# Ordering of the GpSimd mask-building stage for layer 1 attention: reuse of the shared mask buffer across row tiles

A Trainium2 kernel in raw Bass, reviewed for correctness before it was run.

## The reference

~~~python
import numpy as np
import jax
import jax.numpy as jnp
def _softmax(x, axis=-1):
    return jax.nn.softmax(x, axis=axis)
def _gelu(x):
    return jax.nn.gelu(x, approximate=True)
def _silu(x):
    return jax.nn.silu(x)
def _sigmoid(x):
    return jax.nn.sigmoid(x)
def _layernorm(x, axis=-1, eps=1e-05):
    m = jnp.mean(x, axis=axis, keepdims=True)
    v = jnp.var(x, axis=axis, keepdims=True)
    return (x - m) / jnp.sqrt(v + eps)
def _scatter_add(tgt, idx, src, axis=0):
    return tgt.at[idx].add(src)
def _segment_sum(src, seg, n):
    return jax.ops.segment_sum(src, seg, n)
kernel_name = 'mk_adj_resnorm_d2_adj_r2_55b89d'
def setup_inputs(seed: int=0):
    np.random.seed(seed)
    _w = jnp.asarray
    def _rec_inputs():
        import jax
        import jax.numpy as jnp
        _gk = jax.random.key(seed)
        x = -0.0001538 + 1 * jax.random.normal(jax.random.fold_in(_gk, 1), (8, 1024, 384), jnp.float32)
        _w = (1.0 + jnp.arange(1024, dtype=jnp.float32)) ** (-0.5)
        _w = _w / _w.mean()
        _pij = jnp.clip(0.00195312 * _w[:, None] * _w[None, :], 0.0, 1.0)
        _a = jax.random.uniform(jax.random.fold_in(_gk, 2), (8, 1024, 1024)) < _pij
        _a = jnp.logical_or(_a, jnp.swapaxes(_a, -1, -2))
        _a = jnp.logical_or(_a, jnp.eye(1024, dtype=bool))
        _af = _a.astype(jnp.float32)
        _af = _af * jax.random.uniform(jax.random.fold_in(_gk, 3), (8, 1024, 1024), jnp.float32, 0.05, 5.06092)
        adj = _af
        return (x, adj)
    x, adj = _rec_inputs()
    def _L0_gnn_setup():
        import jax, jax.numpy as jnp
        import numpy as np
        D_MODEL = 384
        NHEADS = 8
        D_FF = 1536
        B, N = (8, 512)
        EPS = 1e-06
        def _rmsnorm(x, alpha, gamma):
            x = x * jax.lax.rsqrt(jnp.mean(x * x, axis=-1, keepdims=True) + EPS)
            return alpha * x + gamma
        key = jax.random.key(seed)
        ks = jax.random.split(key, 10)
        d, f = (D_MODEL, D_FF)
        s = 1.0 / np.sqrt(d)
        inp = {'x': jax.random.normal(ks[0], (B, N, d), dtype=jnp.float32), 'attn_bias': jax.random.normal(ks[1], (B, N, N), dtype=jnp.float32), 'wq': jax.random.normal(ks[2], (d, d), dtype=jnp.float32) * s, 'bq': jnp.zeros((d,), jnp.float32), 'wk': jax.random.normal(ks[3], (d, d), dtype=jnp.float32) * s, 'bk': jnp.zeros((d,), jnp.float32), 'wv': jax.random.normal(ks[4], (d, d), dtype=jnp.float32) * s, 'bv': jnp.zeros((d,), jnp.float32), 'wo': jax.random.normal(ks[5], (d, d), dtype=jnp.float32) * s, 'bo': jnp.zeros((d,), jnp.float32), 'w1': jax.random.normal(ks[6], (d, f), dtype=jnp.float32) * s, 'b1': jnp.zeros((f,), jnp.float32), 'w2': jax.random.normal(ks[7], (f, d), dtype=jnp.float32) * (1.0 / np.sqrt(f)), 'b2': jnp.zeros((d,), jnp.float32), 'alpha1': jnp.ones((d,), jnp.float32), 'gamma1': jnp.ones((d,), jnp.float32), 'alpha2': jnp.ones((d,), jnp.float32), 'gamma2': jnp.ones((d,), jnp.float32)}
        return inp
    _L0_gnn_all = _L0_gnn_setup()
    _L0_gnn_in = {k: v for k, v in _L0_gnn_all.items() if k in ('wq', 'bq', 'wk', 'bk', 'wv', 'bv', 'wo', 'bo', 'w1', 'b1', 'w2', 'b2', 'alpha1', 'gamma1', 'alpha2', 'gamma2')}
    del _L0_gnn_all
    def _L1_gnn_setup():
        import jax, jax.numpy as jnp
        import numpy as np
        B, N, D, H = (8, 512, 384, 12)
        HD = D // H
        def _split_heads(x):
            b, n, _ = x.shape
            return x.reshape(b, n, H, HD).transpose(0, 2, 1, 3)
        key = jax.random.key(seed)
        ks = jax.random.split(key, 10)
        input_graph = jax.random.normal(ks[0], (B, N, D), dtype=jnp.float32)
        u = jax.random.uniform(ks[1], (B, N, N), dtype=jnp.float32)
        keep = jax.random.uniform(ks[2], (B, N, N)) < 0.15
        adj = jnp.where(keep, u, 0.0)
        s = 1.0 / np.sqrt(D)
        Wq = jax.random.normal(ks[3], (D, D), dtype=jnp.float32) * s
        bq = jnp.zeros((D,), dtype=jnp.float32)
        Wk = jax.random.normal(ks[4], (D, D), dtype=jnp.float32) * s
        bk = jnp.zeros((D,), dtype=jnp.float32)
        Wv = jax.random.normal(ks[5], (D, D), dtype=jnp.float32) * s
        bv = jnp.zeros((D,), dtype=jnp.float32)
        beta = jnp.asarray(0.1, dtype=jnp.float32)
        return {'input_graph': input_graph, 'adj': adj, 'Wq': Wq, 'bq': bq, 'Wk': Wk, 'bk': bk, 'Wv': Wv, 'bv': bv, 'beta': beta}
    _L1_gnn_all = _L1_gnn_setup()
    _L1_gnn_in = {k: v for k, v in _L1_gnn_all.items() if k in ('Wq', 'bq', 'Wk', 'bk', 'Wv', 'bv', 'beta')}
    del _L1_gnn_all
    return {'x': x, 'adj': adj, 'L0_gnn_wq': _L0_gnn_in['wq'], 'L0_gnn_bq': _L0_gnn_in['bq'], 'L0_gnn_wk': _L0_gnn_in['wk'], 'L0_gnn_bk': _L0_gnn_in['bk'], 'L0_gnn_wv': _L0_gnn_in['wv'], 'L0_gnn_bv': _L0_gnn_in['bv'], 'L0_gnn_wo': _L0_gnn_in['wo'], 'L0_gnn_bo': _L0_gnn_in['bo'], 'L0_gnn_w1': _L0_gnn_in['w1'], 'L0_gnn_b1': _L0_gnn_in['b1'], 'L0_gnn_w2': _L0_gnn_in['w2'], 'L0_gnn_b2': _L0_gnn_in['b2'], 'L0_gnn_alpha1': _L0_gnn_in['alpha1'], 'L0_gnn_gamma1': _L0_gnn_in['gamma1'], 'L0_gnn_alpha2': _L0_gnn_in['alpha2'], 'L0_gnn_gamma2': _L0_gnn_in['gamma2'], 'L1_gnn_Wq': _L1_gnn_in['Wq'], 'L1_gnn_bq': _L1_gnn_in['bq'], 'L1_gnn_Wk': _L1_gnn_in['Wk'], 'L1_gnn_bk': _L1_gnn_in['bk'], 'L1_gnn_Wv': _L1_gnn_in['Wv'], 'L1_gnn_bv': _L1_gnn_in['bv'], 'L1_gnn_beta': _L1_gnn_in['beta']}
def reference(x, adj, L0_gnn_wq, L0_gnn_bq, L0_gnn_wk, L0_gnn_bk, L0_gnn_wv, L0_gnn_bv, L0_gnn_wo, L0_gnn_bo, L0_gnn_w1, L0_gnn_b1, L0_gnn_w2, L0_gnn_b2, L0_gnn_alpha1, L0_gnn_gamma1, L0_gnn_alpha2, L0_gnn_gamma2, L1_gnn_Wq, L1_gnn_bq, L1_gnn_Wk, L1_gnn_bk, L1_gnn_Wv, L1_gnn_bv, L1_gnn_beta):
    import jax
    import jax.numpy as jnp
    def _L0_gnn_ref(x, attn_bias, wq, bq, wk, bk, wv, bv, wo, bo, w1, b1, w2, b2, alpha1, gamma1, alpha2, gamma2):
        import jax, jax.numpy as jnp
        import numpy as np
        D_MODEL = 384
        NHEADS = 8
        D_FF = 1536
        B, N = (8, 512)
        EPS = 1e-06
        def _rmsnorm(x, alpha, gamma):
            x = x * jax.lax.rsqrt(jnp.mean(x * x, axis=-1, keepdims=True) + EPS)
            return alpha * x + gamma
        b, n, d = x.shape
        h = NHEADS
        dh = d // h
        scaling = dh ** (-0.5)
        def split_heads(t):
            return t.reshape(b, n, h, dh).transpose(0, 2, 1, 3)
        q = split_heads(x @ wq + bq)
        k = split_heads(x @ wk + bk)
        v = split_heads(x @ wv + bv)
        scores = jnp.einsum('bhqd,bhkd->bhqk', q, k) * scaling
        scores = scores + attn_bias[:, None, :, :]
        attn = jax.nn.softmax(scores, axis=-1)
        ctx = jnp.einsum('bhij,bhjd->bhid', attn, v)
        ctx = ctx.transpose(0, 2, 1, 3).reshape(b, n, d)
        attn_out = ctx @ wo + bo
        x = _rmsnorm(x + attn_out, alpha1, gamma1)
        ff = jax.nn.silu(x @ w1 + b1) @ w2 + b2
        x = _rmsnorm(x + ff, alpha2, gamma2)
        return x
    def _L1_gnn_ref(input_graph, adj, Wq, bq, Wk, bk, Wv, bv, beta):
        import jax, jax.numpy as jnp
        import numpy as np
        B, N, D, H = (8, 512, 384, 12)
        HD = D // H
        def _split_heads(x):
            b, n, _ = x.shape
            return x.reshape(b, n, H, HD).transpose(0, 2, 1, 3)
        q = _split_heads(input_graph @ Wq + bq)
        k = _split_heads(input_graph @ Wk + bk)
        v = _split_heads(input_graph @ Wv + bv)
        scores = jnp.einsum('bhqd,bhkd->bhqk', q, k) / jnp.sqrt(jnp.asarray(HD, input_graph.dtype))
        adj_e = adj[:, None, :, :]
        scores = scores + beta * adj_e
        scores = jnp.where(adj_e > 0, scores, jnp.asarray(-9000000000000000.0, scores.dtype))
        probs = jax.nn.softmax(scores, axis=-1)
        out = jnp.einsum('bhqk,bhkd->bhqd', probs, v)
        return out.transpose(0, 2, 1, 3).reshape(input_graph.shape[0], input_graph.shape[1], D)
    x = _layernorm(x + _L0_gnn_ref(x, adj, L0_gnn_wq, L0_gnn_bq, L0_gnn_wk, L0_gnn_bk, L0_gnn_wv, L0_gnn_bv, L0_gnn_wo, L0_gnn_bo, L0_gnn_w1, L0_gnn_b1, L0_gnn_w2, L0_gnn_b2, L0_gnn_alpha1, L0_gnn_gamma1, L0_gnn_alpha2, L0_gnn_gamma2), axis=-1)
    x = _layernorm(x + _L1_gnn_ref(x, adj, L1_gnn_Wq, L1_gnn_bq, L1_gnn_Wk, L1_gnn_bk, L1_gnn_Wv, L1_gnn_bv, L1_gnn_beta), axis=-1)
    return x
_drawn_inputs = setup_inputs
def setup_inputs(seed=0):
    import zlib
    import numpy as np
    out = dict(_drawn_inputs(seed))
    spreads = {'L0_gnn_bq': (0.0, 0.8),
     'L0_gnn_bk': (0.0, 0.8),
     'L0_gnn_bv': (0.0, 0.1),
     'L0_gnn_bo': (0.0, 0.1),
     'L0_gnn_b1': (0.0, 0.29),
     'L0_gnn_b2': (0.0, 0.1),
     'L0_gnn_alpha1': (1.0, 0.2),
     'L0_gnn_gamma1': (1.0, 0.2),
     'L0_gnn_alpha2': (1.0, 0.2),
     'L0_gnn_gamma2': (1.0, 0.2),
     'L1_gnn_bq': (0.0, 0.287),
     'L1_gnn_bk': (0.0, 0.8),
     'L1_gnn_bv': (0.0, 0.1)}
    factors = {}
    for name, (base, spread) in spreads.items():
        noise = np.random.default_rng([zlib.crc32(name.encode()), seed]).standard_normal(out[name].shape)
        drawn = base * np.exp(spread * noise) if base else spread * noise
        out[name] = jnp.asarray(drawn.astype(out[name].dtype))
    for name, factor in factors.items():
        out[name] = (out[name] * factor).astype(out[name].dtype)
    return out
~~~

## The kernel before

This version failed with a data race:

~~~text
RaceCondition: Single-core race (core 0)
WRITE(maskt) without proper synchronization with prior op READ(maskt) which is Pool instruction #130, but this WRITE is only synchronized with Pool instructions through #129.
Prior Instruction I-938 :  PL TensorTensor wait:S[mask_step]>=R[Pool_tmp_704] out=[dt.float32@A_set:[[2048, 128], [1, 1024]]] in=[dt.float32@A_set:[[2048, 128], [1, 1024]], dt.float32@maskt_set:[[1024, 128], [1, 1024]]] op=AluOpType.add  update:S[mask_ready]++1
Current Instruction I-943 :  PL TensorScalarPtr out=[dt.float32@maskt_set:[[1024, 128], [1, 1024]]] in=[dt.float32@A_set+1024:[[2048, 128], [1, 1024]], 0, -9000000000000000] op0=AluOpType.is_le reverse0=False op1=AluOpType.mult reverse1=False apply_transpose=False is_tensor_scalar_addr=False is_scalar_tensor_tensor=False is_tensor_tensor_scan=False negate_second_output=False  update:S[mask_step]++1
~~~

Parts that the change does not touch are left out, as marked.

~~~python
from contextlib import ExitStack
import concourse.bass as bass
from concourse import mybir
F32 = mybir.dt.float32
F32R = mybir.dt.float32r
ALU = mybir.AluOpType
ACT = mybir.ActivationFunctionType
P = 128
B, N, D = 8, 1024, 384
FF = 1536
QT = N // P
KT = D // P
CH = 512
NC = N // CH
TPC = CH // P
FT = FF // P
HEADS = (8, 12)
HD = (D // HEADS[0], D // HEADS[1])
GROUP = (2, 4)
VCOL = (64, 32)
RMS_EPS, LN_EPS = 1e-6, 1e-5
MASKED = -9e15
BIG = 3.0e38
STEPS = [QT * h for h in HEADS]
STEP0 = [0, STEPS[0]]
NSTEP = sum(STEPS)
GROUPS = [STEPS[l] // GROUP[l] for l in (0, 1)]
GROUP0 = [0, GROUPS[0]]
NGROUP = sum(GROUPS)
QK = 2 * KT
UNITS = ([("x", k, 0) for k in range(KT)] + [("qk", u, 0) for u in range(2)] + [("v", t, 0) for t in range(TPC)]
         + [("x", k, 1) for k in range(KT)] + [("qk", u, 1) for u in range(2)]
         + [("qk", u, c) for u in range(2, QK) for c in range(NC)] + [("v", t, 1) for t in range(TPC, QT)])
PROJ = len(UNITS)
SPLIT = PROJ - QT
POOL_TILES = 4
TR = 2 * NC * KT
HU = NC * FT
ROOTS = 4 * QT
AHEAD = 3
TS = AHEAD + 1
PTS = 8
AS = 2
ADJ_USES = QT // AS
STAT_LAG, LN_LAG = 1, 3
# ... lines 46 to 62 left out
HELPED = 3
# ... lines 64 to 73 left out
def gnn_kernel(nc, x, adj, wq0, bq0, wk0, bk0, wv0, bv0, wo, bo, w1, b1, w2, b2, al1, ga1, al2, ga2,
               wq1, bq1, wk1, bk1, wv1, bv1, beta, out):
    with ExitStack() as ctx:
        def sb(name, shape, dt=F32, at=ctx):
            return at.enter_context(nc.sbuf_tensor(name, shape, dt))
        def sem(name):
            return ctx.enter_context(nc.semaphore(name))
        def dram(name, shape):
            return nc.dram_tensor(name, shape, F32, kind="Internal").ap()
# ... lines 83 to 86 left out
        X = sb("X", [P, QT, D])
        O = sb("O", [P, QT, D])
        V = sb("V", [P, QT, D])
# ... lines 90 to 99 left out
        OT = sb("OT", [P, 2, P])
# ... lines 101 to 109 left out
        PT = sb("PT", [P, PTS, QT, P], at=attn)
        T = sb("T", [P, TS, N], at=attn)
        sb("below_wqk", [P, P + P], at=attn)
        maskt = sb("maskt", [P, N], at=attn)
        A = sb("A", [P, AS, N], at=attn)
# ... lines 115 to 123 left out
        ps = ctx.enter_context(nc.psum_tensor("ps", [P, 8, CH], F32))
# ... lines 125 to 145 left out
        mask_step = sem("mask_step")
        mask_ready = sem("mask_ready")
        scores_ready = sem("scores_ready")
        sum_ready = sem("sum_ready")
# ... lines 150 to 190 left out
        PIECES = []
# ... lines 192 to 201 left out
        NP_ = len(PIECES)
        PW = 2 * KT * D
# ... lines 204 to 255 left out
            return (i + PTS // 2) % PTS
        def acts_b(l, i):
            return l == 1 and i % 4 == 1
        def rms(link, b, idx, t, gain):
            nc.vector.wait_ge(rms_ready, b * 2 * QT + idx + 1)
            link(nc.vector.scalar_tensor_tensor(out=O[:, t, :], in0=O[:, t, :], scalar=stat[:, t, 2:3], in1=gain,
                                                op0=ALU.mult, op1=ALU.mult))
        def layer_stats(b, src, idx, t):
            nc.vector.bn_stats(stat[:, t, 4:10], src).then_inc(stats_step, 1)
            wait_alone(nc.vector, stats_step, b * 2 * QT + idx + 1)
            nc.vector.bn_aggr(stat[:, t, 10:12], stat[:, t, 4:10]).then_inc(var_ready, 1)
        def layer_norm(b, src, dst, idx, t):
            nc.vector.wait_ge(ln_ready, b * 2 * QT + idx + 1)
            return nc.vector.tensor_scalar(dst, src, stat[:, t, 10:11], stat[:, t, 12:13], ALU.subtract, ALU.mult)
        def inverse_root(pool, b, n, src, eps, dst):
            nc.gpsimd.tensor_tensor(src, src, eps, ALU.add).then_inc(root_step, 1)
            pool.wait_ge(root_step, b * ROOTS + n)
            return nc.gpsimd.tensor_tensor(dst, src, powc, ALU.pow)
        def lo_tr(dve, b, k):
            c, kt = k % (NC * KT) // KT, k % KT
            dve.wait_ge(tr_hi, b * TR + k + 1)
            dve.tensor_tensor(xT1[:, c, 1, kt, :], ps[:, tr_bank(k), :], f32(xT1[:, c, 0, kt, :]), ALU.subtract
                              ).then_inc(tr_lo, 1)
        def tail_sum(dve, b, t):
            dve.wait_ge(pre2_ready, b * QT + t + 1)
            dve.wait_ge(y_step, b * HU + (t // TPC + 1) * FT)
            dve.tensor_tensor(O[:, t, :], ps[:, t % TPC, 0:D], O[:, t, :], ALU.add).then_inc(res_ready, 1)
        def tail_norms(dve, b, link, t):
            rms(link, b, QT + t, t, al2_b)
            dve.wait_ge(pool_step, b * QT + t + 1)
            link(dve.tensor_tensor(O[:, t, :], O[:, t, :], X[:, t, :], ALU.add))
            layer_stats(b, O[:, t, :], t, t)
        def tail_end(dve, b, t):
            layer_norm(b, O[:, t, :], X[:, t, :], t, t).then_inc(x_ready, 1)
        def feed_forward(b, link):
            dve = nc.vector
            for k in range(NC * KT):
                lo_tr(dve, b, k)
            def x1(t):
                rms(link, b, t, t, al1_b)
                dve.tensor_tensor(O[:, t, :], O[:, t, :], ga1_b, ALU.add).then_inc(x1_ready, 1)
            for t in range(QT):
                dve.wait_ge(pre1_ready, b * QT + t + 1)
                dve.wait_ge(ao_ready, b * QT + t + 1)
                dve.tensor_tensor(O[:, t, :], ps[:, ao_bank(t), 0:D], O[:, t, :], ALU.add).then_inc(res_ready, 1)
                if t >= 2:
                    x1(t - 2)
                if t == QT - 2:
                    for k in range(KT):
                        lo_tr(dve, b, NC * KT + k)
            for t in range(QT - 2, QT):
                x1(t)
            for k in range(HU):
                dve.wait_ge(silu_ready, b * HU + k + 1)
                dve.wait_ge(h_hi, b * HU + k + 1)
                dve.tensor_tensor(hT[:, k % 2, 1, :], hs[:, k % 2, :], f32(hT[:, k % 2, 0, :]), ALU.subtract
                                  ).then_inc(h_lo, 1)
                if 2 <= k < 2 + KT:
                    lo_tr(dve, b, NC * KT + KT + k - 2)
                if k == FT:
                    for t in range(TPC):
                        tail_sum(dve, b, t)
                if k >= FT + 3 and k - FT - 3 < TPC:
                    tail_norms(dve, b, link, k - FT - 3)
                if k >= FT + 7 and k - FT - 7 < TPC:
                    tail_end(dve, b, k - FT - 7)
            for t in range(TPC, QT):
                tail_sum(dve, b, t)
        def tr_bank(k):
            if k < NC * KT:
                return k
            return (7, 0, 1)[k % KT] if k < NC * KT + KT else 7
        def ao_bank(t):
            return (6 + t) % 8
        def out_stats(b, t):
            nc.vector.wait_ge(x_free, b * QT + t + 1)
            layer_stats(b, O[:, t, :], QT + t, t)
        def transposed_unit(pe, k):
            c, kt = k % (NC * KT) // KT, k % KT
            for j in range(TPC):
                mm = pe.transpose(ps[:, tr_bank(k), j * P:(j + 1) * P], O[:, c * TPC + j, kt * P:(kt + 1) * P], ident[:])
            mm.then_inc(tr_ready, 1)
        block = ctx.enter_context(nc.Block())
        @block.sync
        def _(sp):
            for t in range(QT):
                sp.dma_start(X[:, t, :], x[0, t * P:(t + 1) * P, :]).then_inc(x_in[t], 16)
            for i in range(NP_ + 2):
                if i < NP_:
                    if i >= 3:
                        sp.wait_ge(w_lo, i - 2)
                    sp.dma_start(raw[i % 3].rearrange("p (k n) -> p k n", k=KT), PIECES[i][0]).then_inc(raw_in[i % 3], 16)
                j = i - 2
                if j >= 0:
                    sp.wait_ge(w_lo, j + 1)
                    s = arena[:, (j % 3) * PW:(j % 3 + 1) * PW].rearrange("p (d n) -> p d n", d=piece_outs(j))
                    for d, dst in enumerate(PIECES[j][2]):
                        sp.dma_start(dst, f32(s[:, d, :])).then_inc(split_out[j % 3], 16)
            for q in range(3):
                sp.wait_ge(split_out[q], 16 * piece_outs(q))
            first_weights(sp, 0)
            for q in range(3):
                sp.wait_ge(split_out[q], all_split(q))
            with sp.Fori(0, B) as b:
                for l in (0, 1):
                    if l == 1:
                        sp.wait_ge(ao_ready, b * QT + QT)
                        first_weights(sp, l)
                    for u in range(QK):
                        copy_stacks(sp, b, l, u, 0)
                        if u + 4 < QK:
                            sp.wait_ge(proj_ready, b * 2 * PROJ + l * PROJ + done("qk", u, 1))
                            sp.dma_start(f32(wqk[:, u, :]), d_qk[l, (u + 4) // 2, u % 2]).then_inc(wqk_in[u], 16)
                        if u == 3:
                            sp.dma_start(adj_rows(0), adj[b, 0:P, :]).then_inc(adj_in[0], 16)
                    for t in range(1, QT):
                        if t >= AS:
                            sp.wait_ge(sum_ready, b * NSTEP + STEP0[l] + (t - AS + 1) * HEADS[l])
                        sp.dma_start(adj_rows(t), adj[b, t * P:(t + 1) * P, :]).then_inc(adj_in[t % AS], 16)
                        if l == 1 and t >= 3:
                            store_and_next(sp, b, t - 3)
                    if l == 0:
                        sp.wait_ge(sum_ready, b * NSTEP + STEPS[0])
                        sp.dma_start(f32(wos[:]).rearrange("p h k n -> p (h k n)"), d_o).then_inc(wo_in, 16)
                        sp.wait_ge(scores_ready, b * NSTEP + STEPS[0])
                        for f in range(FT):
                            w = 2 * half
                            sp.dma_start(f32(arena[:, f * w:(f + 1) * w]), d_ff[f]).then_inc(ff_in[f], 16)
                    else:
                        store_and_next(sp, b, QT - 3)
                        sp.wait_ge(sum_ready, b * NSTEP + NSTEP)
                        wait_alone(sp, pt_ready, b * 2 * NSTEP + 2 * NSTEP)
                        first_weights(sp, 0)
                        for t in range(QT - 2, QT):
                            store_and_next(sp, b, t)
                        for t in range(QT):
                            wait_alone(sp, out_done[t], b * 16 + 16)
            for i in range(4):
                sp.wait_ge(wqk_in[i], 16 * (2 * B * (2 if i < 2 else 1) + 1))
            sp.wait_ge(wv_in, 16 * (2 * B + 1))
            for t in range(QT):
                sp.wait_ge(x_in[t], 16 * (B + 1))
        @block.gpsimd
        def _(pool):
            nc.gpsimd.memset(ident[:], 0.0).then_inc(ident_zero, 1)
            pool.wait_ge(ident_zero, 1)
            nc.gpsimd.affine_select(out=ident[:], in_=ident[:], compare_op=ALU.not_equal, fill=1.0, base=0,
                                    pattern=[[-1, P]], channel_multiplier=1).then_inc(consts_ready, 1)
            nc.gpsimd.memset(powc, -0.5).then_inc(pconst_ready, 1)
            nc.gpsimd.memset(epsr, RMS_EPS).then_inc(pconst_ready, 1)
            nc.gpsimd.memset(epsl, LN_EPS).then_inc(pconst_ready, 1)
            for i, r in enumerate((bo, b2, al1, ga1, al2, ga2)):
                pool.dma_start(rowsc[:, i, :], r.partition_broadcast(P)).then_inc(consts_in, 16)
            for i, r in enumerate((bv0, bv1)):
                pool.dma_start(bvb[:, i, :], r.partition_broadcast(P)).then_inc(consts_in, 16)
            for i, r in enumerate((bq0, bk0, bq1, bk1)):
                pool.dma_start(bqk[:, i // 2, i % 2, :], r.rearrange("(m p) -> p m", p=P),
                               allow_slow_non_contiguous=True).then_inc(bias_in, 16)
            pool.dma_start(b1c, b1.rearrange("(m p) -> p m", p=P), allow_slow_non_contiguous=True).then_inc(bias_in, 16)
            pool.dma_start(betac, beta.partition_broadcast(P)).then_inc(bias_in, 16)
            pool.wait_ge(consts_in, 16 * 8)
            pool.wait_ge(bias_in, 16 * 6)
            pool.wait_ge(pconst_ready, 3)
            for q in range(3):
                pool.wait_ge(split_out[q], all_split(q))
            with pool.Fori(0, B) as b:
                for u in range(POOL_TILES):
                    copy_stacks(pool, b, 0, u, 1)
                def x_plus_bo(t):
                    pool.wait_ge(tr_ready, b * TR + (t // TPC + 1) * KT)
                    nc.gpsimd.tensor_tensor(O[:, t, :], X[:, t, :], bo_b, ALU.add).then_inc(pre1_ready, 1)
                for t in range(QT - 2):
                    x_plus_bo(t)
                for t in range(QT):
                    pool.wait_ge(sq_ready, b * 2 * QT + t + 1)
                    inverse_root(pool, b, t + 1, stat[:, t, 0:1], epsr, stat[:, t, 2:3]).then_inc(rms_ready, 1)
                    if t < 2:
                        x_plus_bo(QT - 2 + t)
                for t in range(QT):
                    nc.gpsimd.tensor_tensor(X[:, t, :], X[:, t, :], ga2_b, ALU.add).then_inc(pool_step, 1)
                for t in range(QT):
                    pool.wait_ge(tr_ready, b * TR + NC * KT + (t // TPC + 1) * KT)
                    nc.gpsimd.tensor_tensor(O[:, t, :], O[:, t, :], b2_b, ALU.add).then_inc(pre2_ready, 1)
                n = QT
                for c in range(NC):
                    for t in range(c * TPC, (c + 1) * TPC):
                        n += 1
                        pool.wait_ge(sq_ready, b * 2 * QT + QT + t + 1)
                        inverse_root(pool, b, n, stat[:, t, 0:1], epsr, stat[:, t, 2:3]).then_inc(rms_ready, 1)
                    for t in range(c * TPC, (c + 1) * TPC):
                        n += 1
                        pool.wait_ge(var_ready, b * 2 * QT + t + 1)
                        inverse_root(pool, b, n, stat[:, t, 11:12], epsl, stat[:, t, 12:13]).then_inc(ln_ready, 1)
                for u in range(POOL_TILES):
                    copy_stacks(pool, b, 1, u, 1)
                for t in range(QT + 2):
                    if t < QT:
                        m = O[:, QT - 3:QT, :].rearrange("p t n -> p (t n)")[:, 0:N] if t == 0 else maskt[:]
                        if t == 1:
                            pool.wait_ge(proj_ready, b * 2 * PROJ + PROJ + done("qk", QK - 1, 1))
                        wait_alone(pool, adj_in[t % AS], b * 32 * ADJ_USES + 16 * (ADJ_USES + t // AS + 1))
                        nc.gpsimd.tensor_scalar(m, adj_rows(t), 0.0, MASKED, ALU.is_le, ALU.mult).then_inc(mask_step, 1)
                        wait_alone(pool, mask_step, b * 2 * QT + 2 * t + 1)
                        nc.gpsimd.tensor_scalar(adj_rows(t), adj_rows(t), betac[:, 0:1], None, ALU.mult).then_inc(mask_step, 1)
                        pool.wait_ge(mask_step, b * 2 * QT + 2 * t + 2)
                        nc.gpsimd.tensor_tensor(adj_rows(t), adj_rows(t), m, ALU.add).then_inc(mask_ready, 1)
                    if t >= 2:
                        pool.wait_ge(norm_done, b * NGROUP + GROUP0[1] + (t - 1) * (HEADS[1] // GROUP[1]))
                        nc.gpsimd.tensor_tensor(O[:, t - 2, :], O[:, t - 2, :], X[:, t - 2, :], ALU.add).then_inc(x_free, 1)
                        pool.wait_ge(var_ready, b * 2 * QT + QT + t - 1)
                        inverse_root(pool, b, 3 * QT + t - 1, stat[:, t - 2, 11:12], epsl,
                                     stat[:, t - 2, 12:13]).then_inc(ln_ready, 1)
        @block.scalar
        def _(act):
            act.wait_ge(bias_in, 16 * 6)
            for l in (0, 1):
                nc.scalar.mul(bqk[:, l, 0, :], bqk[:, l, 0, :], float(HD[l]) ** -0.5).then_inc(w_scaled, 1)
            scaled = 2
            for i in range(NP_):
                act.wait_ge(raw_in[i % 3], 16 * (i // 3 + 1))
                if PIECES[i][1] is not None:
                    nc.scalar.mul(raw[i % 3], raw[i % 3], PIECES[i][1]).then_inc(w_scaled, 1)
                    scaled += 1
                    act.wait_ge(w_scaled, scaled)
                if i >= 3:
                    act.wait_ge(split_out[i % 3], 16 * outs_before(i - 3))
                nc.scalar.copy(split_view(i, 0), raw_view(i)).then_inc(w_hi, 1)
            with act.Fori(0, B) as b:
                for l in (0, 1):
                    for n, (kind, i, c) in enumerate(UNITS):
                        if kind == "v":
                            continue
                        act.wait_ge(proj_ready, b * 2 * PROJ + l * PROJ + n + 1)
                        src, sl = ps[:, bank_of(l, n), :], slice(c * CH, (c + 1) * CH)
                        if kind == "x":
                            nc.scalar.copy(xT[:, 0, i, sl], src).then_inc(proj_hi, 1)
                        else:
                            m, is_k = i // 2, i % 2
                            if c == 0 and m > 0:
                                wait_stacks(act, b, l, m - 1, is_k)
                            nc.scalar.activation(stg[:, is_k, 0, sl], src, ACT.Identity,
                                                 bias=bqk[:, l, is_k, m:m + 1]).then_inc(proj_hi, 1)
                    n = STEPS[l]
                    for i in range(-2, n + GROUP[l] + 2):
                        if i > GROUP[l] and last_of_group(l, i - GROUP[l] - 1):
                            g = (i - GROUP[l] - 1) // GROUP[l]
                            act.wait_ge(pv_ready, b * NGROUP + GROUP0[l] + g + 1)
                            if g >= 2:
                                act.wait_ge(ob_ready, b * NGROUP + GROUP0[l] + g - 1)
                            nc.scalar.copy(OT[:, g % 2, :], ps[:, 6 + g % 2, 0:P]).then_inc(ot_evac, 1)
                        if 0 <= i < n:
                            act.wait_ge(pt_ready, b * 2 * NSTEP + 2 * (STEP0[l] + i) + 1)
                            if i >= PTS:
                                act.wait_ge(pv_ready, b * NGROUP + GROUP0[l] + (i - PTS) // GROUP[l] + 1)
                            if i == PTS // 2:
                                for q in range(2):
                                    wait_stacks(act, b, l, KT - 1, q)
                            nc.scalar.copy(PT[:, pt_slot(i), 0:4, :], ps[:, 4, :].rearrange("p (k q) -> p k q", k=4)
                                           ).then_inc(pt_evacA, 1)
                            if acts_b(l, i):
                                act.wait_ge(pt_ready, b * 2 * NSTEP + 2 * (STEP0[l] + i) + 2)
                                nc.scalar.copy(PT[:, pt_slot(i), 4:8, :], ps[:, 5, :].rearrange("p (k q) -> p k q", k=4)
                                               ).then_inc(pt_evacB, 1)
                        s = i + 2
                        if s < n:
                            t, h = s // HEADS[l], s % HEADS[l]
                            act.wait_ge(sum_ready, b * NSTEP + STEP0[l] + s + 1)
                            nc.scalar.activation(T[:, s % TS, :], T[:, s % TS, :], ACT.Exp, bias=nmax[:, t, h:h + 1],
                                                 scale=-1.0, accum_out=rsum[:, t, h:h + 1]).then_inc(exp_ready, 1)
                    if l == 0:
                        def hi_tr(k):
                            act.wait_ge(tr_ready, b * TR + k + 1)
                            nc.scalar.copy(xT1[:, k % (NC * KT) // KT, 0, k % KT, :], ps[:, tr_bank(k), :]).then_inc(tr_hi, 1)
                        def square(idx, t):
                            act.wait_ge(res_ready, b * 2 * QT + idx + 1)
                            if idx >= 1:
                                act.wait_ge(sq_ready, b * 2 * QT + idx)
                            nc.scalar.activation(sq[:], O[:, t, :], ACT.Square, scale=float(D) ** -0.5,
                                                 accum_out=stat[:, t, 0:1]).then_inc(sq_ready, 1)
                        for k in range(NC * KT):
                            hi_tr(k)
                        for t in range(QT):
                            if t == QT - 1:
                                for k in range(KT):
                                    hi_tr(NC * KT + k)
                            square(t, t)
                        for k in range(HU):
                            f = k % FT
                            bank = ps[:, 4 + k % 3, :]
                            act.wait_ge(h_ready, b * HU + k + 1)
                            if k >= 2:
                                act.wait_ge(h_lo, b * HU + k - 1)
                            nc.scalar.activation(hs[:, k % 2, :], bank, ACT.Silu, bias=b1c[:, f:f + 1]).then_inc(silu_ready, 1)
                            if k >= 2:
                                act.wait_ge(y_step, b * HU + k - 1)
                            nc.scalar.activation(hT[:, k % 2, 0, :], bank, ACT.Silu, bias=b1c[:, f:f + 1]).then_inc(h_hi, 1)
                            if 2 <= k < 2 + KT:
                                hi_tr(NC * KT + KT + k - 2)
                            if k >= FT + 2 and k - FT - 2 < TPC:
                                square(QT + k - FT - 2, k - FT - 2)
                        for j in range(TPC):
                            square(QT + TPC + j, TPC + j)
        @block.vector
        def _(dve):
            dve.wait_ge(consts_in, 16 * 8)
            for i in range(NP_):
                dve.wait_ge(w_hi, i + 1)
                nc.vector.tensor_tensor(split_view(i, 1), raw_view(i), f32(split_view(i, 0)),
                                        ALU.subtract).then_inc(w_lo, 1)
            LINKS = QT * 3
            with dve.Fori(0, B) as b:
                chain = [0]
                def link(ins):
                    chain[0] += 1
                    ins.then_inc(dve_step, 1)
                    dve.wait_ge(dve_step, b * LINKS + chain[0])
                for l in (0, 1):
                    tail = {3: [(tail_norms, 4)], 4: [(tail_norms, 5)], 5: [(tail_norms, 6)], 6: [(tail_norms, 7)],
                            7: [(tail_end, 4)], 8: [(tail_end, 5)], 9: [(tail_end, 6), (tail_end, 7)]}
                    hi = 0
                    for n, (kind, i, c) in enumerate(UNITS):
                        if l == 1:
                            for part, t in tail.get(n, []):
                                if part is tail_norms:
                                    tail_norms(dve, b, link, t)
                                else:
                                    tail_end(dve, b, t)
                        src, sl = ps[:, bank_of(l, n), :], slice(c * CH, (c + 1) * CH)
                        if kind == "v":
                            dve.wait_ge(proj_ready, b * 2 * PROJ + l * PROJ + n + 1)
                            nc.vector.tensor_tensor(V[:, i, :], src[:, 0:D], bvb[:, l, :], ALU.add).then_inc(proj_done, 1)
                            continue
                        hi += 1
                        dve.wait_ge(proj_hi, b * 2 * SPLIT + l * SPLIT + hi)
                        if kind == "x":
                            nc.vector.tensor_tensor(xT[:, 1, i, sl], src, f32(xT[:, 0, i, sl]), ALU.subtract
                                                    ).then_inc(proj_done, 1)
                        else:
                            m, is_k = i // 2, i % 2
                            nc.vector.scalar_tensor_tensor(
                                out=stg[:, is_k, 1, sl], in0=src, scalar=bqk[:, l, is_k, m:m + 1],
                                in1=f32(stg[:, is_k, 0, sl]), op0=ALU.add, op1=ALU.subtract).then_inc(proj_done, 1)
                    n = STEPS[l]
                    G, hd, vc = GROUP[l], HD[l], VCOL[l]
                    for i in range(-AHEAD, n + G + 2 + LN_LAG + 1):
                        s = i + AHEAD
                        if s < n:
                            t, h = s // HEADS[l], s % HEADS[l]
                            if h == 0:
                                if l == 1:
                                    dve.wait_ge(mask_ready, b * QT + t + 1)
                                else:
                                    dve.wait_ge(adj_in[t % AS], b * 32 * ADJ_USES + 16 * (t // AS + 1))
                            if s >= TS:
                                dve.wait_ge(pt_ready, b * 2 * NSTEP + 2 * (STEP0[l] + s - TS) + 2)
                            wait_alone(dve, scores_ready, b * NSTEP + STEP0[l] + s + 1)
                            nc.vector.tensor_tensor_reduce(
                                T[:, s % TS, :].rearrange("p (a n) -> p a n", a=2), ps[:, 2 * (s % 2):2 * (s % 2) + 2, :],
                                adj_rows(t).rearrange("p (a n) -> p a n", a=2), -1.0, BIG, ALU.add, ALU.min,
                                nmax[:, t, h:h + 1]).then_inc(sum_ready, 1)
                        if 0 <= i < n and not acts_b(l, i):
                            dve.wait_ge(pt_ready, b * 2 * NSTEP + 2 * (STEP0[l] + i) + 2)
                            if i >= PTS:
                                dve.wait_ge(pv_ready, b * NGROUP + GROUP0[l] + (i - PTS) // G + 1)
                            if i == PTS // 2:
                                for q in range(2):
                                    wait_stacks(dve, b, l, KT - 1, q)
                            nc.vector.tensor_copy(PT[:, pt_slot(i), 4:8, :], ps[:, 5, :].rearrange("p (k q) -> p k q", k=4)
                                                  ).then_inc(pt_evacB, 1)
                        if i >= 2 and last_of_group(l, i - 2):
                            g = (i - 2) // G
                            t, h0 = g * G // HEADS[l], g * G % HEADS[l]
                            dve.wait_ge(exp_ready, b * NSTEP + STEP0[l] + i - 1)
                            nc.vector.reciprocal(rsum[:, t, h0:h0 + G], rsum[:, t, h0:h0 + G]).then_inc(recip_ready, 1)
                        if i >= G + 2 and last_of_group(l, i - G - 2):
                            g = (i - G - 2) // G
                            t, h0 = g * G // HEADS[l], g * G % HEADS[l]
                            dve.wait_ge(recip_ready, b * NGROUP + GROUP0[l] + g + 1)
                            dve.wait_ge(ob_ready, b * NGROUP + GROUP0[l] + g + 1)
                            nc.vector.tensor_tensor(
                                O[:, t, h0 * hd:(h0 + G) * hd].rearrange("p (h d) -> p h d", h=G),
                                ps[:, 6 + g % 2, 0:P].rearrange("p (h d) -> p h d", h=G)[:, :, 0:hd],
                                rsum[:, t, h0:h0 + G].unsqueeze(2).to_broadcast([P, G, hd]),
                                ALU.mult).then_inc(norm_done, 1)
                        if l == 1:
                            for lag, part in ((STAT_LAG, out_stats), (LN_LAG, layer_norm)):
                                e = i - G - 2 - lag
                                if 0 <= e < n and e % HEADS[1] == HEADS[1] - 1:
                                    t = e // HEADS[1]
                                    if part is out_stats:
                                        out_stats(b, t)
                                    else:
                                        layer_norm(b, O[:, t, :], O[:, t, :], QT + t, t).then_inc(out_ready, 1)
                    if l == 0:
                        feed_forward(b, link)
                assert chain[0] == LINKS, chain[0]
        @block.tensor
        def _(pe):
            pe.wait_ge(consts_ready, 1)
            def split_product(dst, a_hi, a_lo, b_hi, b_lo, first, last):
                pe.matmul(dst, a_hi, b_hi, start=first, stop=False)
                pe.matmul(dst, a_hi, b_lo, start=False, stop=False)
                return pe.matmul(dst, a_lo, b_hi, start=False, stop=last)
            with pe.Fori(0, B) as b:
                for l in (0, 1):
                    for n, (kind, i, c) in enumerate(UNITS):
                        at = bank_of(l, n)
                        bank = ps[:, at, :]
                        if n >= 8:
                            pe.wait_ge(proj_done, b * 2 * PROJ + l * PROJ + n - 7)
                        elif l == 1:
                            if at >= 4 and n == 0:
                                pe.wait_ge(h_hi, b * HU + HU)
                            elif at < 4:
                                pe.wait_ge(res_ready, b * 2 * QT + QT + TPC + at + 1)
                        if kind == "x":
                            for j in range(TPC):
# ... lines 673 to 678 left out
                                mm = pe.transpose(bank[:, j * P:(j + 1) * P], X[:, t, i * P:(i + 1) * P], ident[:])
                        elif kind == "qk":
                            if c == 0:
                                per = (2 if i % 4 < 2 else 1)
# ... lines 683 to 748 left out
                    if l == 0:
# ... lines 750 to 765 left out
                        def hidden(k):
# ... lines 767 to 771 left out
                            if k >= 3:
                                pe.wait_ge(h_hi, b * HU + k - 2)
                            elif k < 2:
                                pe.wait_ge(res_ready, b * 2 * QT + QT - 1 + k)
                            w = arena[:, f * 2 * half:f * 2 * half + half].rearrange("p (h k c) -> p h k c", h=2, k=KT)
# ... lines 777 to 804 left out
_INS = ['x', 'adj'] + ['L0_gnn_' + n for n in _L0] + ['L1_gnn_' + n for n in _L1]
def kernel(**inputs):
# ... lines 807 to 812 left out
    for name in _INS:
# ... lines 814 to 817 left out
        args.append(nc.dram_tensor(f"in_{name}", a.shape, _mybir.dt.from_np(a.dtype), kind="ExternalInput").ap())
    o = nc.dram_tensor("out_0", (B, N, D), _mybir.dt.float32, kind="ExternalOutput").ap()
# ... lines 820 to 823 left out
~~~

## The change

For each of eight row tiles, GpSimd turns the loaded adjacency rows into an additive term: `beta * adj`, plus `MASKED` where the adjacency is not positive. Tile 0 builds its mask in idle space in `O`; tiles 1 to 7 share the single buffer `maskt`. The change makes GpSimd wait, before it overwrites `maskt` for tile 2 and later, until the add that consumed the previous tile's mask has signalled `mask_ready`. Tile 1 keeps its wait on the last q/k projection, whose weights lie where `maskt` lies.

~~~diff
--- before.py
+++ after.py
@@ -452,8 +452,10 @@
                     if t < QT:
                         m = O[:, QT - 3:QT, :].rearrange("p t n -> p (t n)")[:, 0:N] if t == 0 else maskt[:]
                         if t == 1:
                             pool.wait_ge(proj_ready, b * 2 * PROJ + PROJ + done("qk", QK - 1, 1))
+                        elif t > 1:
+                            pool.wait_ge(mask_ready, b * QT + t)
                         wait_alone(pool, adj_in[t % AS], b * 32 * ADJ_USES + 16 * (ADJ_USES + t // AS + 1))
                         nc.gpsimd.tensor_scalar(m, adj_rows(t), 0.0, MASKED, ALU.is_le, ALU.mult).then_inc(mask_step, 1)
                         wait_alone(pool, mask_step, b * 2 * QT + 2 * t + 1)
                         nc.gpsimd.tensor_scalar(adj_rows(t), adj_rows(t), betac[:, 0:1], None, ALU.mult).then_inc(mask_step, 1)
~~~

## The check

The check is the build for the chip, then a run in the instruction-level simulator with its race detector on. The run must end, and the outputs must be finite and agree with the reference within bounds. The ways it can end:

A. it passes
B. a data race: two accesses to the same memory (SBUF, PSUM or DRAM) that nothing orders, a PSUM bank conflict among them
C. a semaphore race: a wait that different increments can meet, or an increment or clear that is not ordered with a wait and can change what the wait sees
D. deadlock or hang: instructions wait on each other for ever, whether the build finds the cycle, the simulator stops, or the run times out
E. NaN or inf turns up in an output or on the way
F. wrong values: finite, but they differ from the reference by more than the check allows
G. a read of memory that was never written or still holds another tile's data, or an access out of bounds
H. the build refuses the kernel: no space, an operand or instruction that the hardware rules do not allow, or a check of the builder such as low-precision accumulation
I. the chip stops the program with an error

## The review, before the run

**The reported race.** The add of one tile reads `maskt`, and the next tile's `tensor_scalar(m, ...)` overwrites it. The Trainium skill's GPSIMD Engine Reference says consecutive Pool instructions are no barrier between the Q7 cores. The old synchronisation stopped at #129, which fits the in-place multiply awaited through `mask_step`. #130 is the add.

The pair fits tiles 1 and 2. Between those two tiles the old code had only the `adj_in` wait. That DMA waits for `sum_ready` of tile 0 (12 sums), and DVE waits for tile 1's mask only at s = 12, afterwards. From tile 2 on, the `root_step` wait in `inverse_root` already follows each add.

**The new wait.** `mask_ready` rises once per tile, 8 per batch. At tile t, adds 0 to t-1 have been issued, so the count can reach `b * QT + t`, exactly the awaited value. It cannot be met before add t-1 ends. The awaited add precedes the wait in Pool's own program, so no cycle arises. A `wait_ge` followed by `wait_alone` is already the form used at t = 1.

**`maskt` at t = 1.** Its bytes appear to overlay `wqk`. The `proj_ready` wait on unit ("qk", 5, 1) covers PE's last read. The previous batch's tile 7 read is behind later `root_step` and `var_ready` waits. `first_weights(sp, 0)` follows `sum_ready` for all steps, and DVE reached those only after tile 7's `mask_ready`.

**Tile 0's mask in `O[5..7]`.** It takes 1024 of 1152 columns. DVE issues `tail_end` for tiles 5 to 7 by unit 9, and `copy_stacks` on Pool should wait for later q/k units, though its body is not shown. DVE writes the new `O[5]` only after `mask_ready` for tile 0.

**Steps within a tile.** Compare, multiply and add are separated by `mask_step` counts 2t+1 and 2t+2, 16 per batch, matching `b * 2 * QT`. Both read-after-write and write-after-read are covered.

**`A` slots.** The DMA for tile t waits for 12(t-1) sums of this layer, so DVE has finished tile t-2. Pool's writes to that slot precede DVE through `mask_ready`. `adj_in` rises by 128 per slot per batch, which agrees with `b * 32 * ADJ_USES`.

**Deadlock.** In iteration t Pool needs `norm_done` of tile t-2, produced at DVE i = 12t-7. There s = 12t-4, which needs only tile t-1's mask. `out_stats` at i = 12t-6 gets `x_free`, and `layer_norm` at i = 12t-4 gets `ln_ready`. DVE asks for tile t's mask at i = 12t-3, and Pool has already built it. The chain closes for t = 8 and 9 too, since DVE runs to i = 105 and the last layer norm is at i = 104.

**Root counts.** 8 + 16 + 8 = 32 = `ROOTS`. The layer 1 index `3 * QT + t - 1` gives 25 to 32.

**Numerics.** Scores near -9e15 vanish under exp, and every row has a positive diagonal. The change alters no arithmetic, shape or allocation.

**Least trust.** The earlier run stopped inside layer 1, apparently in the first batch, so the end of that layer and the wrap into the next batch are not vouched for by it. PE has no explicit bank wait for n < 8 at l = 0 in the visible lines. Banks 6 and 7 could still be read by the last `norm_done` step. If they hold v units, those need the `xT` low halves, which DVE makes after its layer 1 work. `T` and `wv` reuse looks covered by `pt_ready`. `store_and_next` and its last-batch index are not shown.

Chances: A 0.72, B 0.13, C 0.03, D 0.03, E 0.01, F 0.04, G 0.02, H 0.01, I 0.01.

Forecast: A

## The result

The version passed the check.

## Why

**The run before decides the main point.** It stopped because a Pool write to `maskt` was ordered only behind Pool instruction #129, while #130, the add that reads `maskt`, was still open. The two versions differ only by the two lines `elif t > 1:` and `pool.wait_ge(mask_ready, b * QT + t)`. The later version passes.

**Why the wait is enough.** The add that reads `maskt` itself carries `.then_inc(mask_ready, 1)`. In the code shown only this add raises `mask_ready`, once per tile and eight times per batch. When Pool reaches tile t it has issued the adds of tiles 0 to t-1. The count can therefore be `b * QT + t` at most, and only after add t-1 has completed. Tile 1 needs no such wait within its batch, since tile 0's mask lies in `O`.

**Small slips around it.**
- A threshold one higher would wait for tile t's own add, which stands later in the same Pool program. Pool would hang.
- A threshold one lower would, at tile 2, be met by tile 0's add and leave the read of tile 1 open.
- Without `b * QT` the wait would be met at once from the second batch on.

None of these variants was run.

**Which tiles the message names.** The add works on `A_set` at offset 0 and the write reads `A_set+1024`, so the two tiles use different slots. The body of `adj_rows` is left out, so the slots do not fix the trip.
- If tile t takes slot `t % AS`, the add belongs to an even tile from 2 on. `root_step` is then waited for in between.
- If the slots are swapped, the pair can be tiles 1 and 2. Between those two only the `adj_in` wait stands. The DMA behind it needs the 12 sums of tile 0, and DVE waits for tile 1's mask only afterwards.

The second reading agrees with the count #129 and with that pair coming first in program order, but it is not proved. The new wait covers both.

**Within a tile.** Compare, multiply and add are separated by `mask_step` at 2t+1 and 2t+2, sixteen per batch, which matches `b * 2 * QT`. Dropping the first wait would leave the multiply's overwrite of `adj_rows(t)` with no semaphore behind the compare that reads it.

**No cycle.** In trip t Pool needs the norms of tile t-2, which DVE gives at i = 12t-7. DVE asks for tile t's mask at i = 12t-3, after its statistics at 12t-6 and its layer norm at 12t-4. Pool's add for tile t stands before its wait on those norms. To reach trip t, Pool must first finish trip t-1, which for t of 3 and more needs the norms and statistics of tile t-3; DVE gives those by i = 12t-18, well before it asks for the mask.

**What stays open.** The bodies of `copy_stacks`, `store_and_next` and `first_weights`, and most of PE's code, are left out. That they order the memory under `maskt`, `O[5..7]` and PSUM banks 6 and 7 follows from the pass, not from lines that can be read here.

## On a chip

The Trainium skill's GPSIMD Engine Reference says that consecutive Pool instructions do not hold the eight Q7 cores together and that a wait on the producer's semaphore does, so the new wait orders the add before the overwrite there too. The hazard that page describes is a read of partitions that a different core wrote. Here both instructions cover the same 128 partitions, each core its own sixteen, so the page does not show that the old pair would have gone wrong on a chip. Speed and agreement with the reference on a chip are not shown; nothing printed above is a chip run.

## The review in hindsight

The forecast was right. The step that decided it was counting the new threshold: "It cannot be met before add t-1 ends", together with the remark that the awaited add precedes the wait in Pool's own program. The trip count of DVE against Pool, 12t-7 to 12t-3, answered the deadlock question between those two engines as well, as far as the printed lines go.

One gap lies in the account of the earlier race, though its statement may well be right. "The pair fits tiles 1 and 2" was stated from the waits and the count #129, without the slots. The message also prints the slots: `A_set` for the add and `A_set+1024` for the write. With slot `t % AS`, that would be an even tile followed by an odd one, and tile 0 does not read `maskt`, so tiles 1 and 2 fit only if `adj_rows` swaps the slots. The review did not raise this.

The sentence "the `root_step` wait in `inverse_root` already follows each add" holds as the code stands, since in each trip from 2 on that wait comes after the add. The verdict does not depend on it, because the new wait stands at every tile from 2 on.

The place named as least trusted, the end of layer 1 and the wrap of the loop, did no harm in the run.

## What to carry to other kernels

When a buffer is reused by the same engine, look for a wait on the semaphore raised by its last reader or by a later compute instruction of that engine, or for an explicit drain; a wait on an earlier step of the chain does not cover that reader. On GpSimd do not lean on program order for this: the earlier race report shows that the detector does not accept it, and the skill's engine page says that consecutive Pool instructions are no barrier between the cores. For a wait added inside a loop, count the greatest value the semaphore can reach without anything that stands behind the wait: check that the threshold does not exceed it, that it cannot be met before the last reader is done, and that it includes the per-batch base where the count runs on across batches. Check a race report's slot offsets against the trip you believe it names.
